# A change to a kernel

A Trainium2 kernel in raw Bass. Each change is traced through the code before it is run; then its result is given, and at the end why.

## The inputs

From the reference program:

~~~python
kernel_name = 'mk_macaron_d2_jaxref_r8_5c6e75'
~~~

The reference program's inputs, by name, type and shape:

~~~text
L0_attn_x: float32 [8, 512, 128]
L0_attn_A: float32 [32, 32]
L0_attn_Bm: float32 [32, 32]
L0_attn_C: float32 [128, 32]
L0_attn_D: float32 [128]
L0_attn_W_in: float32 [32, 128]
L0_attn_b_in: float32 [32]
L0_ffn_gate_w: float32 [8, 128]
L0_ffn_w1: float32 [8, 128, 512]
L0_ffn_b1: float32 [8, 512]
L0_ffn_w2: float32 [8, 512, 128]
L0_ffn_b2: float32 [8, 128]
L1_attn_w_qkv: float32 [128, 384]
L1_attn_w_out: float32 [128, 128]
L1_ffn_ln_gamma: float32 [128]
L1_ffn_ln_beta: float32 [128]
L1_ffn_mu: float32 [128, 16, 16]
L1_ffn_scale: float32 [1]
L1_ffn_w1: float32 [16, 128, 32]
L1_ffn_b1: float32 [16, 32]
L1_ffn_w2: float32 [16, 32, 128]
L1_ffn_b2: float32 [16, 128]
~~~

## The kernel

This version passes the check below. Parts that the changes do not touch are left out, as marked.

~~~python
from contextlib import ExitStack
import itertools
import concourse.bass as bass
import numpy as np
from concourse import mybir
F32 = mybir.dt.float32
BF16 = mybir.dt.bfloat16
I32 = mybir.dt.int32
ALU = mybir.AluOpType
ACT = mybir.ActivationFunctionType
AX = mybir.AxisListType
P = 128
B, S, D = 8, 512, 128
T = B * S // P
TB = S // P
N = 32
NJ = P // N
LEVELS = 9
E, F = 8, 512
FC = F // P
ROWS = T + E - 1
ME, MS, MH = 16, 16, 32
SLOTS = ME * MS
MG = P // MH
H, DH = 16, 8
Q_PART, K_PART = (0, 0, 1, 0, 2, 1), (0, 1, 0, 2, 0, 1)
STACK = DH * len(Q_PART)
E_AT = (0, 512, 1024, 896)
E_LEN = 1280
BIG = 1e30
MINUS_ONES = float(np.array([0xBF80BF80], np.uint32).view(np.float32)[0])
STACKS = 4
AHEAD = 6
NOWHERE = 8192
EPS = 1e-5
C_ID, C_EM, C_TILE, C_TCOL, C_P1, C_TRI, C_IOTA, C_ONE = 0, 128, 384, 423, 455, 456, 584, 712
C_ALL = C_ONE + 256
R_COS, R_SIN, R_MQ, R_ALL = 0, S, 2 * S, 3 * S
def shape_constants():
    c = np.zeros((P, C_ALL), np.float32)
    p = np.arange(P)
    c[:, C_ID:C_ID + P] = np.eye(P)
    c[:, C_EM:C_EM + E * T] = np.repeat(np.arange(E) - E, T)
    c[:, C_TILE:C_TILE + ROWS] = np.arange(ROWS)
    c[:, C_TCOL:C_TCOL + T] = np.arange(T)
    c[:, C_P1] = p + 1
    c[:, C_TRI:C_TRI + P] = p[:, None] < p[None, :]
    c[:, C_IOTA:C_IOTA + P] = p
    c[:, C_ONE:C_ONE + 256] = 1.0
    return c
def rotary_constants():
# ... lines 52 to 60 stand in the diff
    return c
def later(i):
    return not isinstance(i, int) or i > 0
def peeled(engine, start, stop, body):
    body(start)
    with engine.Fori(start + 1, stop) as i:
        body(i)
class Chain:
    def __init__(self, engine, sem, n=0):
        self.engine, self.sem, self.n = engine, sem, n
        self.shift = 0
    def mark(self, instruction):
        instruction.then_inc(self.sem, 1)
        self.n += 1
    def sync(self):
        self.engine.wait_ge(self.sem, self.n + self.shift)
    def __call__(self, instruction):
        self.mark(instruction)
        self.sync()
def build(nc, a, consts, rotary, out, xhat_dram, yrow_dram, stages="fsf"):
    ctx = ExitStack()
    with ctx:
        def sb(name, shape, dt=F32):
            return ctx.enter_context(nc.sbuf_tensor(name, shape, dt))
        def sem(name):
            return ctx.enter_context(nc.semaphore(name))
        psum = ctx.enter_context(nc.psum_tensor("psum", [P, 8 * 512], F32))
        bank = [psum[:, 512 * i:512 * i + 512] for i in range(8)]
        psum_pair = [psum[:, 1024 * i + 1024:1024 * i + 2048] for i in range(2)]
        x = sb("x", [P, T, D])
        cst = sb("cst", [P, C_ALL])
        ident = cst[:, C_ID:C_ID + P]
        tri = sb("tri", [P, P], BF16)
        ones_bf = sb("ones_bf", [P, P], BF16)
        iota_bf = sb("iota_bf", [P, P], BF16)
        half_stats = sb("half_stats", [P, T, 6])
        st = sb("st", [P, 10, T])
        mean, rstd, shift_by = st[:, 0, :], st[:, 1, :], st[:, 9, :]
        xh = sb("xh", [P, 8, D])
# ... lines 100 to 104 left out
        def carve(area, at, shape, dt=F32):
            n = int(np.prod(shape)) * (2 if dt == BF16 else 4) // 4
# ... lines 107 to 115 left out
        BN = E * D // P
# ... lines 117 to 121 left out
        gate_rows = arena4[0:E, 6400:6400 + D]
# ... lines 123 to 142 left out
        xg = carve(arena4, 1792, (AHEAD, D))
# ... lines 144 to 146 left out
        yg = carve(arena4, 4864, (3, D))
        yback = arena[:, 0:T * D].rearrange("p (t d) -> p t d", t=T)
# ... lines 149 to 153 left out
        c_diag = carve(arena3, 7936, (NJ, D))
# ... lines 155 to 162 left out
        gamma = sb("gamma", [P, D])
        beta = sb("beta", [P, D])
        mscale = sb("mscale", [P, 1])
        mw1 = sb("mw1", [P, ME, MH])
        mw2 = sb("mw2", [P, MG, D])
        mb1 = sb("mb1", [P, MG])
        mb2 = sb("mb2", [P, 2, D])
        xn = carve(arena3, 0, (T, D))
        square = carve(arena4, 0, (8, D))
# ... lines 172 to 175 left out
        slot_in = carve(arena2, 10240, (2, D))
# ... lines 177 to 190 left out
        wqkv = sb("wqkv", [P, 3 * D])
        wqk = sb("wqk", [P, 2, P])
        wqk_turned = sb("wqk_turned", [P, 2, P])
        wout = sb("wout", [P, D])
        q_stack = [carve(arena, 2048 * i, (H // 2, S), BF16) for i in range(STACKS)]
        k_stack = [carve(arena2, 2048 * i, (H // 2, S), BF16) for i in range(STACKS)]
        prob_e = [carve(arena3, TB * E_LEN * i, (TB, E_LEN)) for i in range(2)]
        v_aug = [carve(arena4, 2048 * i, (TB, H, 32)) for i in range(2)]
# ... lines 199 to 206 left out
        row_max = sb("row_max", [P, 2, TB, H])
        m_left = sb("m_left", [P, TB, 2, H // 4])
        m_cut = sb("m_cut", [P, 2, TB, 2, 3, H // 4], BF16)
        m_rows = carve(arena2, 10240, (2, S), BF16)[0:3 * H // 2]
        o_den = sb("o_den", [P, 2 * H])
        o_tok = carve(arena2, 9216, (TB, D))
        o_hd = arena2[:, 9728:9728 + S]
        attw_in, att_w = sem("attw_in"), sem("att_w")
        mixw_in, mix_set = sem("mixw_in"), [sem(f"mix_set{i}") for i in range(4)]
        x_in = [sem(f"x_in{i}") for i in range(4)]
        cst_in, w1_in, w2_in, bias_in, biasrow_in = (sem(n) for n in (
            "cst_in", "w1_in", "w2_in", "bias_in", "biasrow_in"))
        gate_in, scanw_in, a_in = sem("gate_in"), sem("scanw_in"), sem("a_in")
        bf_ready, zeroed, bias_cut, turned_w, placed_w = (sem(n) for n in (
            "bf_ready", "zeroed", "bias_cut", "turned_w", "placed_w"))
        pow_mm, pow_kept, scan_kept = sem("pow_mm"), sem("pow_kept"), sem("scan_kept")
        stored_out, rows_zeroed = sem("stored_out"), sem("rows_zeroed")
        x_done = [sem(f"x_done{i}") for i in range(len(stages) + 1)]
        def mix_loads(sp):
            if "a" in stages:
                sp.dma_start(rot[:], rotary).then_inc(attw_in, 16)
                sp.dma_start(wqkv[:], a["L1_attn_w_qkv"]).then_inc(attw_in, 16)
                for gp, j in itertools.product(range(2), range(4)):
# ... lines 230 to 283 left out
        def setup_vector(dve, chain):
# ... lines 285 to 290 left out
            if "f" in stages:
                dve.wait_ge(bias_in, 16)
                v, left = bsplit[:, 0, :], bsplit[:, 1, :]
                part = [bparts[:, r, :] for r in range(3)]
                chain(nc.vector.tensor_copy(part[0], v))
                chain(nc.vector.tensor_tensor(left, v, part[0], ALU.subtract))
                chain(nc.vector.tensor_copy(part[1], left))
                chain(nc.vector.tensor_tensor(part[2], left, part[1], ALU.subtract))
            dve.sem_inc(bias_cut, 1)
        def scan_setup_scalar(act):
# ... lines 301 to 303 left out
            for j in range(NJ):
# ... lines 305 to 307 left out
                keep.mark(nc.scalar.copy(c_diag[rows, j, :], bank[4][rows, 256:256 + D]))
# ... lines 309 to 320 left out
        def scan_setup_tensor(pe):
# ... lines 322 to 325 left out
            pe.transpose(bank[4][:, 256:256 + D], c_rows[:].rearrange("m j n -> m (j n)"), ident)
# ... lines 327 to 356 left out
        stat_sem, var_sem, root_sem, ready_sem = sem("stat"), sem("var"), sem("root"), sem("ready")
        stats_chain = Chain(None, sem("stats_v"))
# ... lines 359 to 362 left out
        def stats_take(dve, n, g):
# ... lines 364 to 366 left out
            stats_chain.engine = dve
# ... lines 368 to 409 left out
        def wait_normed(engine, s, at, t):
            g, r = t // GT, t % GT
            if g < SHARED:
                engine.wait_ge(s["normed"], at["normed"] + t + 1)
            elif r < TB:
                engine.wait_ge(s["normed"], at["normed"] + GT * SHARED + TB * (g - SHARED) + r + 1)
            else:
                engine.wait_ge(s["normed_v"], at["normed_v"] + TB * (g - SHARED) + r - TB + 1)
        def normalise_vector(dve, n, s, at, g, stored=None, stored_at=None):
# ... lines 419 to 421 left out
            dve.wait_ge(s["turned"], at["turned"] + GT * g)
# ... lines 423 to 428 left out
        def normalise_scalar(act, n, s, at, stored=None, stored_at=None):
            def tiles(g):
                act.wait_ge(ready_sem, GROUPS * n + g + 1)
                for r in range(GT if g < SHARED else TB):
                    if r % TB == 0 and g:
                        act.wait_ge(s["turned"], at["turned"] + GT * g - TB + r)
# ... lines 435 to 439 left out
                for h in range(2):
                    act.wait_ge(s["turned"], at["turned"] + GT * g + TB * h + TB)
# ... lines 442 to 447 left out
        FFN_COUNTS = dict(v=0, normed=BY_SCALAR, normed_v=BY_VECTOR, turned=T, xT_ready=B, gated=B, log_ready=1, exp_ready=1,
# ... lines 449 to 452 left out
        ffn_sems = {k: sem(f"f_{k}") for k in FFN_COUNTS}
        ffn_rings = {k: [sem(f"f_{k}{i}") for i in range(len(v))] for k, v in RING_COUNTS.items()}
        chains = {"f": 0, "m": 0}
        def ffn(n):
# ... lines 457 to 474 left out
            def vector(dve):
# ... lines 476 to 483 left out
                top, esum, prob, first, dest, lane, row = (r_t[:, k, :] for k in range(7))
# ... lines 485 to 489 left out
                chain(nc.vector.tensor_reduce(first, by_token(r_scan[:]), AX.X, ALU.min))
                chain(nc.vector.tensor_tensor(r_one[:], em, over_e(first), ALU.is_equal))
# ... lines 492 to 556 left out
                def result(j, k, used):
# ... lines 558 to 560 left out
                    nc.vector.tensor_copy(yg[:, k % 3, :], bank[6 + k % 2][:, 0:D]).then_inc(s["y_ready"], 1)
# ... lines 562 to 615 left out
            def tensor(pe):
                if n == stages.index("f"):
                    pe.wait_ge(placed_w, 1)
                for i in range(GROUPS):
                    for h in range(2):
                        for k in range(TB):
                            wait_normed(pe, s, at, GT * i + TB * h + k)
                            pe.transpose(bank[h][:, k * P:k * P + P], xh[:, 4 * h + k, :], ident).then_inc(s["turned"], 1)
# ... lines 624 to 662 left out
                def down(j, k):
# ... lines 664 to 666 left out
                    pe.matmul(bank[6 + k % 2][:, 0:D], ones3[:], b2rows[:, bass.ds(e * D, D)], start=True, stop=False)
                    pe.wait_ge(s["hT_ready"], at["hT_ready"] + j + 1)
                    pe.wait_ge(s["hT_ready_a"], at["hT_ready_a"] + j + 1)
                    for c in range(FC):
                        last = pe.matmul(bank[6 + k % 2][:, 0:D], hidT[:, k % 2, c, :], w2[:, bass.ds(e, 1), c, :],
# ... lines 672 to 706 left out
        def scan(n):
            s = {k: sem(f"s{n}_{k}") for k in (
                "normed normed_v turned xT_ready u_mm u_kept ub_mm level_mm level_done d_added y_mm").split()}
            at = dict.fromkeys(s, 0)
            after_finish[n] = lambda dve, g: normalise_vector(dve, n, s, at, g)
            def vector(dve):
                for g in range(2):
                    dve.wait_ge(s["ub_mm"], g + 1)
                    nc.vector.tensor_copy(half(state, g), bank[4 + g][:]).then_inc(s["level_done"], 1)
                for l in range(LEVELS):
                    for g in range(2):
                        dve.wait_ge(s["level_mm"], 2 * l + g + 1)
                        dve.wait_ge(s["level_done"], 2 * l + g + 1)
                        nc.vector.tensor_tensor(half(state, g), half(state, g), bank[6 + g][:], ALU.add).then_inc(s["level_done"], 1)
# ... lines 721 to 727 left out
            def half(v, g):
                return v[:, 4 * g:4 * g + 4, :].rearrange("p b c -> p (b c)")
            def gpsimd(pool):
                pool.wait_ge(scanw_in, 16 * (2 + 3 * NJ))
                for b in range(B):
                    wait_normed(pool, s, at, TB * b + TB - 1)
                    tiles = x[:, TB * b:TB * b + TB, :]
                    pool.tensor_tensor(tiles, tiles, d_rep[:].unsqueeze(1).to_broadcast([P, TB, D]), ALU.add).then_inc(s["d_added"], 1)
            def scalar(act):
                normalise_scalar(act, n, s, at)
                act.wait_ge(scanw_in, 16 * (2 + 3 * NJ))
                for g in range(2):
                    act.wait_ge(s["u_mm"], 4 * g + 4)
                    nc.scalar.activation(half(u1, g), bank[2 + g][:], ACT.Identity, bias=b_in[:, 0:1]).then_inc(s["u_kept"], 1)
            def tensor(pe):
                for g in range(2):
                    for i in range(2):
                        for h in range(2):
                            for k in range(TB):
                                wait_normed(pe, s, at, 16 * g + 8 * i + 4 * h + k)
                                pe.transpose(bank[h][:, k * P:k * P + P], xh[:, 4 * h + k, :], ident).then_inc(s["turned"], 1)
# ... lines 749 to 754 left out
                for g in range(2):
                    pe.wait_ge(s["u_kept"], g + 1)
                    pe.matmul(bank[4 + g][:], bm_diag[:], half(u1, g), start=True, stop=True).then_inc(s["ub_mm"], 1)
                for l in range(LEVELS):
                    step = 1 << l
                    for g in range(2):
                        pe.wait_ge(s["level_done"], 2 * l + g + 1)
                        to = bank[6 + g][:].rearrange("p (b c) -> p b c", b=4)
                        h = state[:, 4 * g:4 * g + 4, :]
                        if step < P:
                            pe.matmul(to[:, :, step:], a_pow[:, l, 64:], h[:, :, 0:P - step], start=True, stop=True)
                            last = pe.matmul(to[:, :, 0:step], a_pow[:, l, 32:160], h[:, :, P - step:], start=True, stop=True)
                        else:
                            shift = N * step // P
                            last = pe.matmul(to, a_pow[:, l, 64 - shift:192 - shift], h, start=True, stop=True)
# ... lines 770 to 780 left out
        MIX_COUNTS = dict(v=0, centered=GROUPS * BY_ACT, centered_v=GROUPS * (GT - BY_ACT), scaled=B, xn=B, squared=T, norm_sqrt=GROUPS, unit_ready=GROUPS, unit=B, turned=T,
# ... lines 782 to 785 left out
        mix_sems = {k: sem(f"m_{k}") for k in MIX_COUNTS}
        def mix(n):
# ... lines 788 to 793 left out
            def shift_vector(g):
                for b in (2 * g, 2 * g + 1):
                    nc.vector.wait_ge(s["scaled"], at["scaled"] + b + 1)
                    tiles = xn[:, TB * b:TB * b + TB, :]
                    nc.vector.tensor_tensor(tiles, tiles, beta[:].unsqueeze(1).to_broadcast([P, TB, D]), ALU.add).then_inc(s["xn"], 1)
# ... lines 799 to 813 left out
            def vector(dve):
# ... lines 815 to 818 left out
                stats_chain.engine = dve
# ... lines 820 to 835 left out
                        nc.vector.tensor_reduce(neg_c[:, bass.ds(b, 1), 2 * j:2 * j + 2], bank[2 + j][:].rearrange("p (k s) -> p k s", k=2),
                                                AX.X, ALU.max, negate=True).then_inc(s["max_c"], 1)
                def max_d(b):
                    for j in range(2):
                        dve.wait_ge(s["logit_d"], at["logit_d"] + 2 * b + j + 1)
                        nc.vector.tensor_reduce(neg_d[:, bass.ds(b, 1), j:j + 1], bank[4 + j][:], AX.X, ALU.max, negate=True).then_inc(s["max_d"], 1)
                def keep_c(b):
                    dve.wait_ge(s["turn_c1"], at["turn_c1"] + b + 1)
                    nc.vector.tensor_copy(combT[:, 1, bass.ds(b, 1), :], bank[7][:]).then_inc(s["kept_c1"], 1)
                def keep_d(b, h):
                    dve.wait_ge(s["turn_d1"], at["turn_d1"] + b + 1)
                    nc.vector.tensor_copy(disp[:, h, 2:4, :].rearrange("p k s -> p (k s)"), bank[7][:]).then_inc(s["kept_d1"], 1)
                    nc.vector.reciprocal(inv_d[:, bass.ds(b, 1), :], sum_d[:, bass.ds(b, 1), :]).then_inc(s["weights"], 1)
                def keep_in(b):
                    dve.wait_ge(s["in_mm"], at["in_mm"] + b + 1)
                    dve.wait_ge(s["weights"], at["weights"] + b + 1)
                    for j in range(2):
                        nc.vector.tensor_scalar(slot_in[:, j, :], bank[1][:, j * D:j * D + D], inv_d[:, bass.ds(b, 1), j:j + 1], None,
                                                ALU.mult).then_inc(s["in_kept"], 1)
                def step(b, h):
                    keep_c(b)
                    max_c(b + 1)
                    keep_d(b, h)
                    max_d(b + 1)
                    keep_in(b)
                max_c(0)
                max_d(0)
                step(0, 0)
                for i in range(3):
                    step(2 * i + 1, 1)
                    step(2 * i + 2, 0)
                keep_c(7)
                keep_d(7, 1)
                keep_in(7)
                chain(nc.vector.reciprocal(inv_c[:], sum_c[:]))
                chain(nc.vector.tensor_scalar(inv_c[:], inv_c[:], 0.5, None, ALU.mult))
                chains["m"] = chain.n
                if n + 1 == stages.index("a"):
# ... lines 874 to 883 stand in the diff
                for h in range(2):
                    for j in range(2):
                        dve.wait_ge(s["out_mm"], at["out_mm"] + 2 * h + j + 1)
                        nc.vector.tensor_tensor(slot_out[:, h, 4 * j:4 * j + 4, :], bank[2 + 2 * h + j][:].rearrange("p (b d) -> p b d", b=4),
                                                mb2[:, h, :].unsqueeze(1).to_broadcast([P, 4, D]), ALU.add).then_inc(s["out_kept"], 1)
                def residual(b):
                    dve.wait_ge(s["y_mm"], at["y_mm"] + b + 1)
                    for k in range(TB):
                        t = TB * b + k
                        nc.vector.scalar_tensor_tensor(x[:, t, :], bank[Y_BANK[b % 4]][:, k * D:k * D + D], inv_c[:, t:t + 1], x[:, t, :],
                                                       ALU.mult, ALU.add).then_inc(x_done[n + 1], 1)
                if n + 1 in first_batch:
                    residual(0)
                    residual(1)
                    stats_take(dve, n + 1, 0)
                    stats_finish(dve, n + 1, 0)
                    residual(2)
                    residual(3)
                    stats_take(dve, n + 1, 1)
                    first_batch[n + 1]["vector"](dve, 0)
                    residual(4)
                    residual(5)
                    first_batch[n + 1]["vector"](dve, 1)
                    residual(6)
                    first_batch[n + 1]["vector"](dve, 2)
                    stats_finish(dve, n + 1, 1)
                    leftover[n + 1] = residual
                    return
                for b in range(B):
                    residual(b)
                    if b % 2:
                        stats_after(dve, n + 1, b // 2)
            Y_BANK = (6, 0, 1, 4)
            def gpsimd(pool):
                pool.wait_ge(mixw_in, MIXW)
                def scaled(g):
                    for b in (2 * g, 2 * g + 1):
# ... lines 921 to 926 left out
                        pool.tensor_tensor(tiles, tiles, gamma[:].unsqueeze(1).to_broadcast([P, TB, D]), ALU.mult).then_inc(s["scaled"], 1)
                def units(b):
# ... lines 929 to 931 left out
                    if b >= 2:
                        pool.wait_ge(s["turned"], at["turned"] + TB * (b - 1))
                    pool.tensor_tensor(xh[:, TB * h:TB * h + TB, :], xn[:, tiles, :], st[:, 4, tiles].unsqueeze(2).to_broadcast([P, TB, D]),
# ... lines 935 to 943 left out
            def scalar(act):
# ... lines 945 to 959 left out
                def copy_xT(b, h):
                    act.wait_ge(s["turned"], at["turned"] + TB * b + TB)
# ... lines 962 to 1025 left out
            def tensor(pe):
# ... lines 1027 to 1030 left out
                def turn_tokens(b, h):
# ... lines 1032 to 1034 left out
                    for k in range(TB):
                        pe.transpose(bank[0][:, k * P:k * P + P], xh[:, TB * h + k, :], ident).then_inc(s["turned"], 1)
# ... lines 1037 to 1067 left out
                def slots_in(b, h):
                    for m in range(2):
                        pe.wait_ge(s[f"kept_d{m}"], at[f"kept_d{m}"] + b + 1)
                    for j in range(2):
                        for k in range(TB):
                            last = pe.matmul(bank[1][:, j * D:j * D + D], disp[:, h, k, j * P:j * P + P], xn[:, bass.ds(TB * b + k, 1), :],
# ... lines 1074 to 1106 left out
                pe.wait_ge(mixw_in, MIXW)
                for g in range(MG):
                    if g >= 2:
                        pe.wait_ge(s["h_gelu"], at["h_gelu"] + MG * (g - 1))
                    for q in range(MG):
                        last = pe.matmul(bank[g % 2][MH * q:MH * q + MH, 0:P], mw1[:, MG * g + q, :],
                                         slotT[:, MG * g + q].rearrange("p b s -> p (b s)"), start=True, stop=True)
                    last.then_inc(s["h_mm"], 1)
                for h in range(2):
                    pe.wait_ge(s["h_gelu"], at["h_gelu"] + MG * (2 * h + 2))
                    for j in range(2):
                        for b in range(4 * j, 4 * j + 4):
                            for g in (2 * h, 2 * h + 1):
                                r = 64 * (g % 2)
                                last = pe.matmul(bank[2 + 2 * h + j][r:r + 64, (b % 4) * D:(b % 4) * D + D],
                                                 hid_diag[:, g, b].rearrange("p q s -> p (q s)"), mw2[:, g, :], start=True, stop=True)
                        last.then_inc(s["out_mm"], 1)
                pe.wait_ge(s["out_kept"], at["out_kept"] + 4)
                for b in range(B):
                    if b == 5 and n + 1 in first_batch:
                        first_batch[n + 1]["tensor"](pe, 0)
                    if b >= 4:
                        pe.wait_ge(x_done[n + 1], TB * (b - 3))
                    for k in range(TB):
                        for j in range(2):
                            last = pe.matmul(bank[Y_BANK[b % 4]][:, k * D:k * D + D], combT[:, j, b, k * P:k * P + P], slot_out[:, j, b, :],
                                             start=(j == 0), stop=(j == 1))
                    last.then_inc(s["y_mm"], 1)
                if n + 1 in first_batch:
                    first_batch[n + 1]["tensor"](pe, 1)
            return dict(sync=lambda sp: None, vector=vector, scalar=scalar, tensor=tensor, gpsimd=gpsimd)
        def attention(n):
            s = {k: sem(f"a{n}_{k}") for k in (
                "normed misc_mm misc_read max_mm max_read exp_mm "
                "prob masked values sums_mm sums_read m_steps m_rows steps set_up".split())}
            turned_in = [sem(f"a{n}_turned_in{i}") for i in range(2)]
            sines = [sem(f"a{n}_sines{i}") for i in range(2)]
# ... lines 1144 to 1156 stand in the diff
                steps_in = ("xt", "p1", "s1", "p0", "s0") if b < 2 else ("xt", "p0", "s0", "p1", "s1")
                if b < 2:
                    at_body, at_slot = (-1,) * 5, tuple(range(5 * b, 5 * b + 5))
                else:
                    at_body, at_slot = (b - 2,) * 5, (10, 11, 12, 13, 14)
                for step, i, slot in zip(steps_in, at_body, at_slot):
                    JOBS[i].append((slot, step, b))
                JOBS[b] += [(7, "v", b), (9, "m0", b)]
                JOBS[b + 1].append((1, "m1", b))
                JOBS[b + 2] += [(2, "n0", b), (4, "n1", b), (6, "to", b), (8, "wo", b)]
            for i in BODIES:
                JOBS[i].sort()
            ORDER = {}
            for i in BODIES:
                for slot, step, b in JOBS[i]:
                    ORDER[step, b] = len(ORDER)
            def jobs_at(i, hh):
                return [(step, b, ORDER[step, b]) for slot, step, b in JOBS[i] if slot == hh]
            def maxing(i):
                return 0 <= i < B
            def exp_at(i, hh):
                at = H * i + hh - LAG
                return divmod(at, H) if 0 <= at < H * B else None
            def misc_bank(m):
                first_tail = ORDER["n0", B - 1]
                if m < 10:
                    return (7, 2, 3, 5, 7, 5, 2, 3, 7, 5)[m]
                return bank_at_tail[m - first_tail] if m >= first_tail else 7
            SUM_AT = {(1, 2): (0,), (2, 1): (1,), (3, 1): (2, 3)}
            MAX_UNITS = ((3,), (2, 0), (1,))
            EXP_AT = {0: (0, 0), 1: (1, 0), 3: (1, 3 * P), 2: (2, 0)}
            N_UNITS = 3 * H
            MAX_BANKS, EXP_BANKS = 3, 3
            PAIRS = H // 2
            def max_head(hh):
                return 1 - hh % 2, hh // 2
            def exp_head(hh):
                return hh % 2, hh // 2
            bank_at_tail = (7, 0, 3, 4)
            def group_of(i, hh):
                at = (H * i + hh - LAG) // 4 - 1
# ... lines 1198 to 1200 left out
            def cut_of(b):
                return cut_second if b == 1 else cut
            FIRST = [found for hh in range(5) for found in jobs_at(-1, hh)]
            SECOND = [found for hh in range(5, 10) for found in jobs_at(-1, hh)]
            def tensor(pe, ahead=None):
                def job(step, b, m):
                    to = bank[misc_bank(m)]
# ... lines 1208 to 1211 left out
                    elif m == ORDER["n1", B - 1]:
                        pe.wait_ge(s["max_read"], 3 * H * B)
                    elif m and not ORDER["n1", B - 1] < m < ORDER["to", B - 1]:
                        pe.wait_ge(s["misc_read"], m)
                    if step == "xt":
                        for k in range(TB):
                            pe.wait_ge(s["normed"], TB * b + k + 1)
                            last = pe.transpose(to[:, k * P:k * P + P], xh[:, 4 * (b % 2) + k, :], ident)
                    elif step[0] in "ps":
                        w = wqk if step[0] == "p" else wqk_turned
                        last = pe.matmul(to[:], w[:, int(step[1]), :], xT[:, b % 2, :], start=True, stop=True)
                    elif step == "v":
                        for k in range(TB):
                            last = pe.matmul(to[:, k * P:k * P + P], xT[:, b % 2, k * P:k * P + P], wqkv[:, 2 * D:], start=True, stop=True)
                    elif step[0] == "m":
                        half = int(step[1])
                        pe.wait_ge(s["m_steps"], 4 * (2 * b + half + 1))
                        for k in range(TB):
                            last = pe.transpose(to[0:3 * HALF, :].bitcast(BF16)[:, k * P:k * P + P],
                                                m_cut[:, half, k].rearrange("p a c h -> p (a c h)"), ident_bf[:])
                    elif step[0] == "n":
                        pe.wait_ge(s["sums_read"], 2 * (b + 1))
                        for i in range(TB):
                            k = 2 * int(step[1]) + i // 2
                            last = pe.transpose(to[:, i * P:i * P + P], o_t[b % 2][:, i % 2, k * P:k * P + P], ident)
                    elif step == "to":
                        for k in range(TB):
                            last = pe.transpose(to[:, k * P:k * P + P], o_tok[:, k, :], ident)
                    elif step == "wo":
                        for k in range(TB):
                            last = pe.matmul(to[:, k * P:k * P + P], o_hd[:, k * P:k * P + P], wout[:], start=True, stop=True)
                    last.then_inc(s["misc_mm"], 1)
                def maxima(b, hh, unit, k, last):
                    number = 3 * (H * b + hh) + unit
                    to = bank[number % MAX_BANKS]
# ... lines 1247 to 1251 left out
                    mm = pe.matmul(to[:, col:col + (k + 1) * P], q_stack[b % STACKS][rows, h, k * P:k * P + P],
                                   k_stack[b % STACKS][rows, h, 0:(k + 1) * P], start=True, stop=True)
                    if last:
                        mm.then_inc(s["max_mm"], 1)
                def exponents(b, hh, k):
                    unit, col = EXP_AT[k]
                    number = N_UNITS * b + 3 * hh + unit
                    if k != 3 and number >= EXP_BANKS:
                        pe.wait_ge(s["prob"], number - EXP_BANKS + 1)
                    a, h = exp_head(hh)
                    rows = slice(64 * a, 64 * a + STACK + 3)
                    mm = pe.matmul(bank[MAX_BANKS + number % EXP_BANKS][:, col:col + S - k * P], k_stack[b % STACKS][rows, h, k * P:k * P + P],
                                   q_stack[b % STACKS][rows, h, k * P:], start=True, stop=True)
                    if k != 1:
                        mm.then_inc(s["exp_mm"], 1)
                def sums(b, g, blocks):
                    number = TB * b + g
                    if blocks[0] == 0:
                        pe.wait_ge(s["masked"], PAIRS * b + 2 * g + 2)
                        pe.wait_ge(s["values"], 2 * b + 2)
                        if number and g % 2 == 0:
                            pe.wait_ge(s["sums_read"], number // 2)
                    for k in blocks:
                        for j in range(4):
                            a, h = exp_head(4 * g + j)
                            last = pe.matmul(bank[6][32 * j:32 * j + 32, k * P:], v_aug[b % 2][:, k, HALF * a + h, :],
                                             prob_e[g % 2][:, j, E_AT[k]:E_AT[k] + S - k * P], start=(k == 0 and g % 2 == 0), stop=(k == TB - 1 and g % 2 == 1))
                    if blocks[-1] == TB - 1:
                        last.then_inc(s["sums_mm"], 1)
                def side(i, hh, turn):
                    found = group_of(i, hh)
                    if found and (hh % 4, turn) in SUM_AT:
                        sums(*found, SUM_AT[hh % 4, turn])
                    if turn == (1 if hh % 2 == 0 else 2):
                        for step, b, m in jobs_at(i, hh):
                            job(step, b, m)
                if ahead is not None:
                    pe.wait_ge(att_w, 1)
                    for step, b, m in (FIRST, SECOND)[ahead]:
                        job(step, b, m)
# ... lines 1292 to 1308 stand in the diff
                            eb, eh = ex
                            if eh % HALF == 0:
                                pe.wait_ge(m_in[eh // HALF], 32 * (eb + 1))
                            exponents(eb, eh, 0)
                        if mx:
                            maxima(i, hh, 0, 3, True)
                        side(i, hh, 0)
                        if ex:
                            exponents(eb, eh, 1)
                        if mx:
                            maxima(i, hh, 1, 2, False)
                        if ex:
                            exponents(eb, eh, 3)
                        if mx:
                            maxima(i, hh, 1, 0, True)
                        side(i, hh, 1)
                        if ex:
                            exponents(eb, eh, 2)
                        if mx:
                            maxima(i, hh, 2, 1, True)
                        side(i, hh, 2)
            def vector(dve, ahead=None):
                steps = Chain(dve, s["steps"])
                def row_maxima(b, hh):
                    a, h = max_head(hh)
                    if b >= 2 and hh % HALF == 0:
                        dve.wait_ge(s["m_steps"], 4 * (2 * (b - 2) + hh // HALF + 1))
                    head = HALF * a + h
                    for unit, blocks in enumerate(MAX_UNITS):
                        number = 3 * (H * b + hh) + unit
                        frm = bank[number % MAX_BANKS]
                        dve.wait_ge(s["max_mm"], number + 1)
                        if number >= 2:
                            dve.wait_ge(s["max_read"], number - 1)
                        for k in blocks:
                            col = 3 * P if k == 0 else 0
                            n_keys = (k + 1) * P
                            last = nc.vector.tensor_tensor_reduce(masked_scores[:, number % 2, col:col + n_keys], frm[:, col:col + n_keys], mask[:, S - n_keys:],
                                                                  1.0, -3e38, ALU.add, ALU.max, row_max[:, b % 2, k, head:head + 1])
                        last.then_inc(s["max_read"], 1)
                def job(step, b, m):
# ... lines 1350 to 1357 left out
                    elif step[0] == "n":
                        half = int(step[1])
                        if b == B - 1 and half:
# ... lines 1361 to 1363 left out
                        steps(nc.vector.reciprocal(o_den[:].rearrange("p (n e) -> p n e", e=2), got[:, :, :, DH]))
                        nc.vector.tensor_tensor(o_tok[:, 2 * half:2 * half + 2, :].rearrange("p k (n e c) -> p (k n) e c", e=2, c=DH), got[:, :, :, 0:DH],
                                                o_den[:].rearrange("p (n e) -> p n e", e=2).unsqueeze(3).to_broadcast([P, 16, 2, DH]),
# ... lines 1367 to 1381 left out
                for i in BODIES[1:]:
                    for hh in range(H):
# ... lines 1384 to 1393 left out
                        if maxing(i):
# ... lines 1395 to 1398 left out
            def scalar(act):
# ... lines 1400 to 1408 left out
                def exponentials(b, hh):
                    g, j = hh // 4, hh % 4
                    for unit, (first, last) in enumerate(((0, S), (S, 2 * S), (2 * S, 2 * S + 2 * P))):
                        number = N_UNITS * b + 3 * hh + unit
                        act.wait_ge(s["exp_mm"], number + 1)
                        nc.scalar.activation(prob_e[g % 2][:, j, first:last], bank[MAX_BANKS + number % EXP_BANKS][:, 0:last - first],
                                             ACT.Exp, scale=DH ** -0.5).then_inc(s["prob"], 1)
                def job(step, b, m):
# ... lines 1417 to 1427 left out
                    elif step[0] == "m":
                        half = int(step[1])
                        act.wait_ge(s["misc_mm"], m + 1)
                        if b:
                            act.wait_ge(m_in[half], 32 * b)
                        nc.scalar.copy(m_rows[:, half, :], bank[misc_bank(m)][0:3 * HALF, :].bitcast(BF16)[:, 0:S]).then_inc(s["m_rows"], 1)
                        act.wait_ge(s["m_rows"], 2 * b + half + 1)
                        act.sem_inc(s["misc_read"], 1)
                    elif step == "v":
                        act.wait_ge(s["misc_mm"], m + 1)
                        act.wait_ge(s["set_up"], VALUES_SET_UP)
                        values = bank[misc_bank(m)][:].rearrange("p (n e l d) -> p n e l d", e=2, l=2, d=DH)
                        for e in range(2):
                            nc.scalar.copy(v_halves[b % 2][:, :, e, :, 16 * e:16 * e + DH], values[:, :, e]).then_inc(s["values"], 1)
                        act.wait_ge(s["values"], 2 * b + 2)
                        act.sem_inc(s["misc_read"], 1)
                    elif step == "to":
# ... lines 1445 to 1455 left out
                for i in BODIES[1:]:
                    for hh in range(H):
# ... lines 1458 to 1482 left out
            def gpsimd(pool):
                setup = Chain(pool, s["set_up"])
                for i in range(2):
                    setup(pool.memset(v_aug[i][:], 0.0))
                    for e in range(2):
                        setup(pool.memset(v_halves[i][:, :, e, :, 16 * e + DH:16 * e + DH + 1], 1.0))
# ... lines 1489 to 1514 left out
                def cut_maxima(b, half):
                    m_steps = Chain(pool, s["m_steps"], 4 * (2 * b + half))
                    v = row_max[:, b % 2].rearrange("p k (a h) -> p k a h", a=2)[:, :, :, QUARTER * half:QUARTER * half + QUARTER]
                    c = [m_cut[:, half, :, :, r, :] for r in range(3)]
                    pool.wait_ge(s["max_read"], 3 * (H * b + HALF * half + HALF))
                    if b:
                        pool.wait_ge(s["misc_mm"], ORDER[f"m{half}", b - 1] + 1)
# ... lines 1522 to 1524 left out
                    m_steps.mark(pool.tensor_tensor(c[2], m_left[:], c[1], ALU.subtract))
                for i in range(B + 1):
                    keys_next = 1 if i >= 1 and i + 1 < B else 0
                    if i:
                        cut_maxima(i - 1, 1)
                        causal(i - 1, 1)
                    if i == 0:
                        cut_maxima(0, 0)
                    if keys_next:
                        rotate(pool, pool, i + 1, 1, 0, 2)
                    if i:
                        causal(i - 1, 2)
                    if keys_next:
                        rotate(pool, pool, i + 1, 1, 2, 4)
                    if i:
                        causal(i - 1, 3)
                    if keys_next:
                        rotate(pool, pool, i + 1, 1, 4, 6)
                    if i:
                        for pair in range(4, PAIRS):
                            if pair == 6 and i < B:
                                cut_maxima(i, 0)
                            causal(i - 1, pair)
                    if i + 2 < B:
                        rotate(pool, pool, i + 2, 0, 0, 3)
                    if i < B:
                        causal(i, 0)
                    if i + 2 < B:
                        rotate(pool, pool, i + 2, 0, 3, 6)
            def rotate(engine, issue, b, m, first, last):
                part = [cut_of(b)[:, m, r, :] for r in range(3)]
                v, w = raw[:, m, :], swapped_of(b)[:, m, :]
                for op in range(first, last):
                    if op:
                        engine.wait_ge(turned_in[m], 6 * b + op)
                    if op == 0:
                        engine.wait_ge(raw_in[m], b + 1)
                        issue.tensor_tensor(v, v, cos, ALU.mult).then_inc(turned_in[m], 1)
# ... lines 1563 to 1569 stand in the diff
                    elif op == 3:
                        issue.tensor_tensor(part[1], v, part[0], ALU.subtract).then_inc(turned_in[m], 1)
                    elif op == 4:
                        issue.tensor_tensor(v, v, part[0], ALU.subtract).then_inc(turned_in[m], 1)
# ... lines 1574 to 1580 stand in the diff
                if part == 0 and b >= STACKS:
                    engine.wait_ge(s["exp_mm"], N_UNITS * (b - STACKS + 1))
# ... lines 1583 to 1603 stand in the diff
                for part in range(3):
                    stack_part(sp, 1, 0, part)
                for i in BODIES[1:]:
                    if 1 <= i <= B:
                        maximum(i - 1, 1)
                    if i >= 1 and i + 1 < B:
                        for part in range(3):
                            stack_part(sp, i + 1, 1, part)
                    if 1 <= i < B:
                        maximum(i, 0)
                    if i + 2 < B:
                        for part in range(3):
                            stack_part(sp, i + 2, 0, part)
            first_batch[n] = dict(tensor=tensor, vector=vector)
            return dict(sync=sync, vector=vector, scalar=scalar, tensor=tensor, gpsimd=gpsimd)
        kinds = {"f": ffn, "s": scan, "m": mix, "a": attention}
        parts = [kinds[k](n) for n, k in enumerate(stages)]
        block = ctx.enter_context(nc.Block())
        @block.sync
        def _(sp):
            load_sync(sp)
            for part in parts:
                part["sync"](sp)
            to = out.rearrange("b (k p) d -> p (b k) d", p=P)
            for g in range(GROUPS):
                sp.wait_ge(x_done[len(stages)], GT * g + GT)
                sp.dma_start(to[:, GT * g:GT * g + GT, :], x[:, GT * g:GT * g + GT, :]).then_inc(stored_out, 16)
            sp.wait_ge(stored_out, 16 * GROUPS)
        @block.scalar
        def _(act):
            load_scalar(act)
            for part in parts:
                part["scalar"](act)
        @block.vector
        def _(dve):
            for g in range(GROUPS):
                stats_after(dve, 0, g)
            setup_vector(dve, Chain(dve, sem("setup_v")))
            for part in parts:
                part["vector"](dve)
        @block.gpsimd
        def _(pool):
            setup_gpsimd(pool)
            for part in parts:
                part["gpsimd"](pool)
        @block.tensor
        def _(pe):
            setup_tensor(pe)
            for part in parts:
                part["tensor"](pe)
STAGES = "fsfmam"
def kernel(**inputs):
# ... lines 1656 to 1658 left out
    arrays = {f"in_{k}": np.ascontiguousarray(v) for k, v in inputs.items()}
# ... lines 1660 to 1662 left out
    out = nc.dram_tensor("out", (B, S, D), F32, kind="ExternalOutput").ap()
    xhat_dram = nc.dram_tensor("xhat_rows", (B * S, D), F32).ap()
    yrow_dram = nc.dram_tensor("result_rows", (B * S, D), F32).ap()
    build(nc, {k[3:]: v for k, v in ap.items()}, ap["in_consts"], ap["in_rotary"], out, xhat_dram, yrow_dram, STAGES)
    return run_bass_kernel_spmd(nc, [arrays], core_ids=[0]).results[0]["out"]
~~~

## The check

Each version is built for the chip and then run in the instruction-level simulator with its race detector on. The run must end, and the outputs must be finite and agree with the reference within bounds. A version can fail by a data race, a semaphore race, a deadlock, NaN or inf, wrong values, a read of memory that it has not written, or a refusal by the build. The simulator fills memory that was never written with NaN and refuses most reads of bytes that still belong to an earlier tile. The race detector takes semaphore waits and drains, with what follows from them, as order. Queue order serves between TensorE's matmuls and transposes, except in the row-tile case below; on another engine it does not order a compute instruction's write after an earlier compute instruction's read, whatever the distance. It also counts as data races, when nothing orders them, two engines on one PSUM bank and 32-partition quadrant, reads included; two matmuls from different row tiles of one tiling mode into one bank and quadrant; and two Pool instructions in which different Q7 cores both read or both write the same 16 partitions, the cores being counted from each operand's start partition. A wait on an engine's compute instruction covers its earlier compute instructions. Most reads of SBUF or PSUM bytes last written under another tensor's name are refused, padding included.

## Change 1, to the kernel above

~~~diff
--- before.py
+++ after.py
@@ -52,9 +52,9 @@
     c = np.zeros((P, R_ALL), np.float32)
     inv_freq = (1.0 / np.float32(10000.0) ** (np.arange(0, DH, 2, dtype=np.float32) / DH)).astype(np.float32)
     freqs = np.arange(S, dtype=np.float32)[None, :] * inv_freq[:, None]
-    dim = (np.arange(P) // (H // 4)) % DH % (DH // 2)
+    dim = (np.arange(P) // (H // 2)) % DH % (DH // 2)
     c[:, R_COS:R_COS + S] = np.cos(freqs)[dim]
-    upper = (np.arange(P) // (H // 4)) % DH >= DH // 2
+    upper = (np.arange(P) // (H // 2)) % DH >= DH // 2
     c[:, R_SIN:R_SIN + S] = np.sin(freqs)[dim] * np.where(upper, 1, -1)[:, None]
     p = np.arange(P)
     c[:, R_MQ + S - P:R_MQ + S] = np.where(p[None, :] > p[:, None], -BIG, 0)
@@ -874,10 +874,10 @@
                     dve.wait_ge(attw_in, 16 * 10)
                     nc.vector.tensor_copy(ident_bf[:], ident)
                     for m in range(2):
-                        w = wqkv[:, m * D:m * D + D].rearrange("p (a h d) -> p a d h", a=4, d=DH)
-                        for half in range(4):
-                            nc.vector.tensor_copy(wqk[:, m, :].rearrange("p (a d h) -> p a d h", a=4, d=DH)[:, half], w[:, half])
-                            turned = wqk_turned[:, m, :].rearrange("p (a d h) -> p a d h", a=4, d=DH)[:, half]
+                        w = wqkv[:, m * D:m * D + D].rearrange("p (a h d) -> p a d h", a=2, d=DH)
+                        for half in range(2):
+                            nc.vector.tensor_copy(wqk[:, m, :].rearrange("p (a d h) -> p a d h", a=2, d=DH)[:, half], w[:, half])
+                            turned = wqk_turned[:, m, :].rearrange("p (a d h) -> p a d h", a=2, d=DH)[:, half]
                             nc.vector.tensor_copy(turned[:, 0:DH // 2], w[:, half, DH // 2:])
                             last = nc.vector.tensor_copy(turned[:, DH // 2:], w[:, half, 0:DH // 2])
                     last.then_inc(att_w, 1)
@@ -1144,13 +1144,10 @@
             raw_in = [sem(f"a{n}_raw_in{i}") for i in range(2)]
             stack_in = [sem(f"a{n}_stack_in{i}") for i in range(2)]
             m_in = [sem(f"a{n}_m_in{i}") for i in range(2)]
-            stack_begun = [sem(f"a{n}_stack_begun{i}") for i in range(2)]
-            stack_rest = [sem(f"a{n}_stack_rest{i}") for i in range(2)]
+            stack_first = [sem(f"a{n}_stack_first{i}") for i in range(2)]
             HALF, QUARTER = H // 2, H // 4
             BODIES = range(-1, B + 2)
-            FOURS_IN = 16 * 2 * len(Q_PART)
-            def stacks_landed(b):
-                return 2 * FOURS_IN * b
+            STACK_DMAS = 16 * 2 * len(Q_PART)
             LAG = 12
             JOBS = {i: [] for i in BODIES}
             for b in range(B):
@@ -1292,17 +1289,15 @@
                     return
                 pe.wait_ge(x_done[n], T - TB)
                 pe.wait_ge(s["misc_read"], 10)
-                for m in range(2):
-                    pe.wait_ge(stack_begun[m], FOURS_IN)
                 for i in BODIES[1:]:
-                    if i and maxing(i):
+                    if maxing(i):
                         for m in range(2):
-                            pe.wait_ge(stack_in[m], stacks_landed(i))
+                            if i:
+                                pe.wait_ge(stack_in[m], STACK_DMAS * i)
+                            else:
+                                pe.wait_ge(stack_first[m], STACK_DMAS)
                     for hh in range(H):
                         mx, ex = maxing(i), exp_at(i, hh)
-                        if (i, hh) == (0, HALF):
-                            for m in range(2):
-                                pe.wait_ge(stack_rest[m], FOURS_IN)
                         if (i, hh) == (0, LAG):
                             pe.wait_ge(x_done[n], T)
                         if ex:
@@ -1563,7 +1558,7 @@
                     elif op == 1:
                         engine.wait_ge(sines[m], b + 1)
                         if b >= 2:
-                            engine.wait_ge(stack_in[m], stacks_landed(b - 1))
+                            engine.wait_ge(stack_in[m], STACK_DMAS * (b - 1))
                         issue.tensor_tensor(part[0], v, w, ALU.add).then_inc(turned_in[m], 1)
                     elif op == 2:
                         issue.tensor_tensor(v, v, w, ALU.add).then_inc(turned_in[m], 1)
@@ -1574,7 +1569,7 @@
                     else:
                         issue.tensor_tensor(part[2], v, part[1], ALU.subtract).then_inc(turned_in[m], 1)
             PART_READY = (2, 4, 6)
-            def stack_part(engine, b, m, part, fours=(0, 1)):
+            def stack_part(engine, b, m, part):
                 engine.wait_ge(turned_in[m], 6 * b + PART_READY[part])
                 if b < STACKS:
                     engine.wait_ge(s["set_up"], stack_set_up(b))
@@ -1583,21 +1578,18 @@
                 to, parts = ((q_stack, Q_PART), (k_stack, K_PART))[m]
                 for r in range(len(parts)):
                     if parts[r] == part:
-                        for a, u in itertools.product(range(2), fours):
-                            first = 64 * a + 32 * u
-                            landed = (stack_begun, stack_rest)[u] if b == 0 else stack_in
-                            engine.dma_start(to[b % STACKS][64 * a + DH * r:64 * a + DH * r + DH, QUARTER * u:QUARTER * u + QUARTER, :],
-                                             cut_of(b)[first:first + 32, m, part, :]).then_inc(landed[m], 16)
+                        for a in range(2):
+                            engine.dma_start(to[b % STACKS][64 * a + DH * r:64 * a + DH * r + DH, :, :],
+                                             cut_of(b)[64 * a:64 * a + 64, m, part, :]).then_inc((stack_in if b else stack_first)[m], 16)
             def sync(sp):
                 def maximum(b, half):
                     sp.wait_ge(s["m_rows"], 2 * b + 1 + half)
                     for a in range(2):
                         sp.dma_start(q_stack[b % STACKS][64 * a + STACK:64 * a + STACK + 3, QUARTER * half:QUARTER * half + QUARTER, :],
                                      m_rows[3 * QUARTER * a:3 * QUARTER * a + 3 * QUARTER, half, :]).then_inc(m_in[half], 16)
-                for fours in ((0,), (1,)):
-                    for part in range(3):
-                        for m in (1, 0):
-                            stack_part(sp, 0, m, part, fours)
+                for part in range(3):
+                    for m in (1, 0):
+                        stack_part(sp, 0, m, part)
                 for part in range(3):
                     stack_part(sp, 1, 1, part)
                 maximum(0, 0)
~~~

### Trace

1. The hunks, in order.
   - `rotary_constants`: the divisor inside `dim` and `upper` goes from `H // 4` = 4 to `H // 2` = 8. It touches the R_COS and R_SIN tables.
   - End of the mix `vector`: `wqk` and `wqk_turned` are built with a=2 in place of a=4. Columns are permuted, shapes are the same, and `att_w` is on the last copy.
   - Attention semaphores: `stack_begun` and `stack_rest` become `stack_first`. `FOURS_IN` and `stacks_landed` become `STACK_DMAS` = 16*2*6 = 192.
   - PE: two waits for block 0 become one on `stack_first`. Later blocks wait `STACK_DMAS * i`.
   - `rotate` op 1: the wait becomes `STACK_DMAS * (b - 1)`.
   - `stack_part`: 64-partition source DMAs, two per r, replace four of 32 partitions.
   - `sync`: block 0 is issued in one pass instead of two.

2. Weight column order. In `"p (a h d) -> p a d h", a=2, d=8` the missing h is 128/16 = 8, so `w[:, half]` is [P, 8, 8]. The destination `"p (a d h)"` places column 64a + 8d + h, holding head 8a + h, dim d. The turned copy writes d 0..3 from w d 4..7 and d 4..7 from w d 0..3. Halves 0 and 1 cover all 128 columns for each m. All of these are DVE copies into SBUF with the same 4-byte dtype as before. `last.then_inc(att_w, 1)` stays on the last one, and a wait on it covers the earlier copies; PE waits `att_w` in the `ahead` path. No column is left unwritten.

3. Do the rotary tables follow? The matmul `w[:, int(step[1]), :]` as stationary operand puts column c on output partition c. For c = 64a + 8d + h, `c // 8` = 8a + d and `% DH` = d, and `% 4` gives the frequency. Samples: c=0 gives d 0, c=37 gives 4 (upper, frequency 0), c=127 gives 15 % 8 = 7 (frequency 3). `upper` is d >= 4, which matches the half-swap. Cos, sine sign and weight layout agree.

4. Stack placement. Old source rows 64a + 32u + 4d + h4 went to `[64a + 8r + d, 4u + h4]`, head 8a + 4u + h4. New source rows 64a + 8d + h, walked in order, meet a destination of shape [8, 8, S], walked d then h, so row 8d + h lands at [64a + 8r + d, h]. Element counts are 64*512 against 8*8*512 = 32768 each. Head 8a + h sits at (a, h) as before, so `max_head`, `exp_head`, `row_max` at `HALF * a + h`, `maximum` and `v_halves` keep the same meaning. For r=5, a=1 the rows are 104..111, below the maxima rows 112..114. The destination steps partitions in dim 0 only; its later dims stay in the row. The source is 64 partitions by 512 bf16. The descriptor count is far under the 65,535 per engine that the Trainium skill's DMA page states.

5. Semaphore totals. Each Q_PART and K_PART has six entries, each matched by exactly one part. Per (b, m): 6 r * 2 a = 12 DMAs * 16 = 192. `stack_first[m]` gets 192 from block 0 only, and PE waits 192: equal. `stack_in[m]` gets 192 for each b >= 1. At i=1 PE waits 192 (block 1), at i=4 it waits 768 (1..4), at i=7 it waits 1344 (1..7): exact. The old 24 DMAs of block 1 gave 384 = `stacks_landed(1)`, so the scale change is consistent.

6. Can a wait be met by other increments? Block 2's DMAs share `stack_in` with block 1's. `stack_part(2, ...)` waits `turned_in[m]` >= 14, which needs op 1 of block 2, and that op waits `stack_in[m]` >= 192*(2-1), all of block 1. So block 2 increments only after block 1 is complete. A middle trip, b=5: op 1 waits 768, blocks 1..4. Blocks 0 and 1 may be in flight together, since block 1 has no such wait; they sit on different semaphores through `(stack_in if b else stack_first)[m]`. That closes the count.

7. Is `cut` overwritten while block 0's DMAs read it? `cut_of(2)` is `cut`, the buffer of block 0, and the op 1 wait of block 2 counts only block 1's DMAs. Same-queue order is not relied on here. Follow op 0: `engine.wait_ge(raw_in[m], b + 1)` = 3. Raw of block 2 comes from jobs at body 0: steps xt, p0, s0, p1, s1 in slots 10..14, so p0 is issued at hh=11 and p1 at hh=13. PE runs those after its wait for both `stack_first` >= 192 at i=0. The copy of raw hangs on `misc_mm` of that job; the copy itself is left out, but its data dependence is the one that raw needs. So op 0, hence op 1, follows block 0's landing. Block 3 writes `cut` again after `stack_in` >= 384, which includes block 2. Block 1 alone uses `cut_second`.

8. Is a read of `q_stack`/`k_stack` in body 0 ahead of its data? Heads 0..7 read h 0..3 and heads 8..15 read h 4..7. The old code delayed the second wait to hh = HALF; the new one takes the whole at i=0 before any `maxima`. `maxing(0)` is true, so the branch with `else` runs. `exponents` start at hh = LAG = 12, later still. For stack reuse at b >= 4, `exp_mm` >= 48*(b-3) guards part 0, and later parts come after it on sync. Block b-4's maxima matmuls precede its last exponents in PE completion order, so the wider destination over all eight h is covered.

9. Could the earlier full wait deadlock? Block 0's DMAs wait only `turned_in[m]` >= 2, 4, 6 and `set_up`. The old first pass already demanded all six ops for u=0, so the rest needs nothing more. `turned_in` for block 0 needs raw of block 0, whose jobs p and s sit in FIRST, issued in the `ahead` calls. PE then waits `misc_read` 10, untouched. Sync reaches `maximum(0, 0)`, waiting `m_rows` 1, only after block 0's DMAs and block 1's keys are issued. Block 1's keys need jobs in SECOND (slots 5..9 of body -1), also ahead of body 0. No wait points back into PE's body 0.

10. Stale names. `stack_begun`, `stack_rest`, `FOURS_IN`, `stacks_landed` and `fours` appear in no printed line after the change. `QUARTER` and `HALF` remain defined. The DVE, ACT and Pool loops partly left out cannot be inspected for such names; the verdict does not rest on them. Neither SBUF nor the semaphore count grows (two fewer semaphores).

11. Weighing. The layout change is carried through weights, tables and stacks together, and the counts are exact for first, middle and last blocks. The riskiest access is block 2's write into `cut` against block 0's DMA reads, closed by PE's `pe.wait_ge(stack_first[m], STACK_DMAS)` ahead of the jobs that feed `raw_in`. The forecast is that the version passes.

Verdict before the run: it passes the check (chance of passing: 93 in 100).

### Result

The version passed the check. It also gave the right result on a Trainium2 chip.

## Why change 1 passed

A near version failed with a semaphore race:

~~~text
SemaphoreRace: PE (I-18292) waits for semaphore $248 a4_stack_in1 >= 192, which can be met by SP (I-151) (incremented it to 16), SP (I-152) (incremented it to 32), SP (I-153) (incremented it to 48), SP (I-154) (incremented it to 64), SP (I-155) (incremented it to 80), SP (I-156) (incremented it to 96), SP (I-167) (incremented it to 112), SP (I-168) (incremented it to 128), SP (I-169) (incremented it to 144), SP (I-170) (incremented it to 160), SP (I-179) (incremented it to 176), SP (I-180) (incremented it to 192) and also by SP (I-155) (incremented it to 80), SP (I-156) (incremented it to 96), SP (I-167) (incremented it to 112), SP (I-168) (incremented it to 128), SP (I-169) (incremented it  [cut]
~~~

From that version to this one:

~~~diff
--- before.py
+++ after.py
@@ -1145,4 +1145,5 @@
             stack_in = [sem(f"a{n}_stack_in{i}") for i in range(2)]
             m_in = [sem(f"a{n}_m_in{i}") for i in range(2)]
+            stack_first = [sem(f"a{n}_stack_first{i}") for i in range(2)]
             HALF, QUARTER = H // 2, H // 4
             BODIES = range(-1, B + 2)
@@ -1292,5 +1293,8 @@
                     if maxing(i):
                         for m in range(2):
-                            pe.wait_ge(stack_in[m], STACK_DMAS * (i + 1))
+                            if i:
+                                pe.wait_ge(stack_in[m], STACK_DMAS * i)
+                            else:
+                                pe.wait_ge(stack_first[m], STACK_DMAS)
                     for hh in range(H):
                         mx, ex = maxing(i), exp_at(i, hh)
@@ -1555,5 +1559,5 @@
                         engine.wait_ge(sines[m], b + 1)
                         if b >= 2:
-                            engine.wait_ge(stack_in[m], STACK_DMAS * b)
+                            engine.wait_ge(stack_in[m], STACK_DMAS * (b - 1))
                         issue.tensor_tensor(part[0], v, w, ALU.add).then_inc(turned_in[m], 1)
                     elif op == 2:
@@ -1577,5 +1581,5 @@
                         for a in range(2):
                             engine.dma_start(to[b % STACKS][64 * a + DH * r:64 * a + DH * r + DH, :, :],
-                                             cut_of(b)[64 * a:64 * a + 64, m, part, :]).then_inc(stack_in[m], 16)
+                                             cut_of(b)[64 * a:64 * a + 64, m, part, :]).then_inc((stack_in if b else stack_first)[m], 16)
             def sync(sp):
                 def maximum(b, half):
~~~

The risky place is the count of landed stack DMAs. Nothing makes block 1's key DMAs wait for block 0's: `sync` issues `stack_part(sp, 1, 1, part)` right after block 0's parts, and the `b >= 2` guard in `rotate` skips both blocks. Each block adds 12 × 16 = 192 per `m`.

The near version counted both blocks on `stack_in[m]`. PE's first wait there was 192. The message lists I-151 to I-156, I-167 to I-170, I-179 and I-180 as one way to meet it: 6 + 4 + 2 DMAs, which matches K_PART's parts 0, 1 and 2 for block 0. The other set starts at I-155 and is cut off. It leaves out I-151 to I-154, so to reach twelve increments it needs four from outside block 0. Those must be block 1's key DMAs, since op 1 of block 2 first waits for 384.

Here `(stack_in if b else stack_first)[m]` gives block 0 its own semaphore, and PE waits for `stack_first[m]` in full. From block 1 on, `stack_in` is exact, because block 1 is the first to count on it, and for b >= 2 op 1 of block b waits `STACK_DMAS * (b - 1)` before block b's DMAs can start.

The rule comes from the message and from the Trainium skill's DMA page: completion on a queue is not FIFO, and two DMAs in flight on one semaphore can fill each other's count. The kernel before the change used `stack_begun` and `stack_rest` for the same purpose. This version also gave the right result on the chip; a chip run of the near version is not run.

The trace in hindsight. The forecast was right. Step 6 decided it: blocks 0 and 1 may be in flight together and "sit on different semaphores", while block 2 waits for all of block 1. Step 5's totals recount correctly: 192 per block and `m`, then 192, 768 and 1344 at i = 1, 4 and 7. Step 7 rested on the left-out copy that feeds `raw_in`, and step 10 could not inspect the left-out loops for old names. The pass settles for the checker the reuse of `cut` and the absence of a stale name on any path that was built. The right result supports the matching permutation of weights, rotary tables and stacks in steps 2 to 4.

To carry over. When DMAs of successive blocks count on one semaphore, check for every wait that counts only the earlier block that the next block's DMAs cannot start before the earlier block's full count has been waited for. Where the first two blocks are issued without such a wait and some wait counts only the first, they need separate semaphores.
